# A change to a kernel

A Trainium2 kernel in raw Bass. Each change is traced through the code before it is run; then its result is given, and at the end why.

## The inputs

The reference program's inputs, by name, type and shape:

~~~text
x: float32 [16, 128, 128]
cond_8: float32 [16, 8]
L0_cond_W_base: float32 [128, 128]
L0_cond_b_base: float32 [128]
L0_cond_As: float32 [8, 16, 128]
L0_cond_Bs: float32 [8, 128, 16]
L0_attn_Wq: float32 [128, 128]
L0_attn_Wk: float32 [128, 128]
L0_attn_Wv: float32 [128, 128]
L0_attn_Wg: float32 [128, 128]
L0_attn_Wo: float32 [128, 128]
L0_attn_gamma: float32 [128]
L0_attn_beta: float32 [128]
L0_cond2_W_up: float32 [8, 256, 128]
L0_cond2_b_up: float32 [8, 256]
L0_cond2_W_gate: float32 [8, 256, 128]
L0_cond2_b_gate: float32 [8, 256]
L0_cond2_W_down: float32 [8, 128, 256]
L0_cond2_b_down: float32 [8, 128]
L0_ffn_router_w: float32 [8, 128]
L0_ffn_w1: float32 [8, 512, 128]
L0_ffn_b1: float32 [8, 512]
L0_ffn_w2: float32 [8, 128, 512]
L0_ffn_b2: float32 [8, 128]
~~~

## The kernel

This version passes the check below. Parts that the changes do not touch are left out, as marked.

~~~python
from contextlib import ExitStack
import numpy as np
import concourse.bass as bass
from concourse import mybir
F32 = mybir.dt.float32
BF16 = mybir.dt.bfloat16
I32 = mybir.dt.int32
U32 = mybir.dt.uint32
ALU = mybir.AluOpType
ACT = mybir.ActivationFunctionType
AX_X = mybir.AxisListType.X
P = 128
NB = 16
E = 8
NH = 16
GB = 4
NG = NB // GB
GT = GB * P
NT = NB * P
H2 = 256
FF = 512
FC = FF // P
TOPK = 2
LN_EPS = 1e-5
LORA_SCALE = 2.0
ROW = P + 2
REGION = NT + P
DUMMY = E * REGION
JOBS = (NT * TOPK + E * (P - 1)) // P
RING = 3
NOWHERE = 1 << 20
BUG, BDO, B2O, NBIAS = 0, E * 2 * H2, E * (2 * H2 + P), E * (2 * H2 + 2 * P)
C_BEFORE = P + E * 32
C_RANKS = C_BEFORE + P
C_ROUTER = C_RANKS + 2 * E
C_COLS = C_ROUTER + E
C_BIAS = C_COLS + 3
SMALL = C_BIAS + NBIAS // P
assert JOBS % RING == 0
def adaln_attn_ffn_kernel(nc, xT, w_first, w_rest, w_upgate, w_down, w_1, w_2, small, cond_row, cond_T,
                          dest, job_no, out):
    v_rows = nc.dram_tensor("v_rows", [NG, P, GT], F32).ap()
    bias_rows = nc.dram_tensor("bias_rows", [3, NBIAS], BF16).ap()
    routed = nc.dram_tensor("routed", [DUMMY + P, ROW], F32).ap()
    mixed = nc.dram_tensor("mixed", [TOPK * NT, P], F32).ap()
    with ExitStack() as ctx:
        def sb(name, shape, dt=F32):
            return ctx.enter_context(nc.sbuf_tensor(name, shape, dt))
        def sem(name):
            return ctx.enter_context(nc.semaphore(name))
        x_sb = sb("x_sb", [P, NT])
        wf = sb("wf", [P, 2 * P])
        wr = sb("wr", [P, 6 * P])
        wug = sb("wug", [P, E * 2 * H2])
        wd = sb("wd", [P, E * 2 * P])
        w1j = sb("w1j", [P, RING, FF + FC])
        w2 = sb("w2", [P, E * FC * P])
        crow_w = sb("crow_w", [1, NB, E])
        ccol = sb("ccol", [P, NB])
# ... lines 60 to 62 left out
        brow = sb("brow", [P, NBIAS], BF16)
        small_sb = sb("small_sb", [P, SMALL])
        ident = small_sb[:, 0:P]
        sel = small_sb[:, P:P + E * 32].rearrange("p (e c) -> p e c", e=E)
        bef_f = small_sb[:, C_BEFORE:C_BEFORE + P]
        rk = small_sb[:, C_RANKS:C_RANKS + 2 * E].rearrange("p (a e) -> p a e", a=2)
        wrt = small_sb[:, C_ROUTER:C_ROUTER + E]
        cols = small_sb[:, C_COLS:C_COLS + 3]
        b_in = small_sb[:, C_BIAS:SMALL]
        bef = sb("bef", [P, P], BF16)
        ones = sb("ones", [P, P], BF16)
        dst = sb("dst", [P, NB, TOPK], U32)
# ... lines 75 to 80 left out
        prod = sb("prod", [P, E, GT])
# ... lines 82 to 89 left out
        x1T = sb("x1T", [P, GT])
        cmax = sb("cmax", [1, NB])
        ceq = sb("ceq", [1, NB, E])
        crk = sb("crk", [1, NB])
        cexp = sb("cexp", [1, NB], I32)
        silu_sb = sb("silu_sb", [P, 2, H2])
        hid = sb("hid", [P, 2, H2])
        hidT = sb("hidT", [P, 2, H2])
        c_sb = sb("c_sb", [P, GT])
        cT = sb("cT", [P, GT])
        rows = sb("rows", [P, GB, TOPK, ROW])
        x1 = sb("x1", [P, NB, P])
        lg = sb("lg", [P, GB, E])
        lg2 = sb("lg2", [P, GB, E])
# ... lines 104 to 111 left out
        wdiff = sb("wdiff", [P, GB])
        M = sb("M", [P, GB, E], BF16)
        Mpre = sb("Mpre", [P, GB + 1, E], BF16)
        slot_f = sb("slot_f", [P, TOPK, GB])
        slot = sb("slot", [P, TOPK, GB], U32)
        cnt = sb("cnt", [1, E])
        ctiles = sb("ctiles", [1, E])
        cmp16 = sb("cmp16", [1, E, NB])
# ... lines 120 to 127 left out
        jwex = sb("jwex", [1, JOBS], I32)
# ... lines 129 to 131 left out
        late = state[:, :, :, :].rearrange("p g e t -> p (g e t)")
# ... lines 133 to 148 left out
        bank = [ctx.enter_context(nc.psum_tensor(f"bank{i}", [P, GT], F32)) for i in range(8)]
        B_XC, B_HK, B_A, B_Q, B_Y = bank[0:5]
        B_ROW, B_W = bank[5:7], bank[7]
        J_H, J_X, J_O = bank[0:3], bank[3], bank[4:7]
        names = """s_x0 s_x s_wf s_wr s_cond s_small s_crow s_late s_ugd s_w2 s_bias_out s_bias_rows s_pad s_padrow s_vst s_scatter s_out
            ones_ready brow_zero before_ready bias_split expert_ready ccol_ready
            pe_h pe_xc pe_v pe_k pe_g pe_q pe_y pe_yt pe_zt pe_o
            act_hs act_xc act_v act_k act_a act_y act_sd act_zn
# ... lines 157 to 161 left out
        S = {n: sem(n) for n in names}
        s_vload = [sem(f"s_vload{e}") for e in range(E)]
        s_job = [sem(f"s_job{r}") for r in range(RING)]
        s_put_idx = [sem(f"s_put_idx{r}") for r in range(RING)]
        s_put_res = [sem(f"s_put_res{r}") for r in range(RING)]
        s_put = [sem(f"s_put{r}") for r in range(RING)]
        s_w1j = [sem(f"s_w1j{r}") for r in range(RING)]
        s_y = [sem(f"s_y{g}") for g in range(NG)]
        block = ctx.enter_context(nc.Block())
        def grp(g):
            return bass.ds(g * GT, GT)
        def pad_experts(eng, half):
            eng.wait_ge(S["pads_ready"], 1)
            with eng.Fori(half * (E // 2), (half + 1) * (E // 2)) as e:
                r = eng.value_load(padr[0:1, bass.ds(e, 1)], min_val=0, max_val=DUMMY - P)
                eng.dma_start(routed[bass.ds(r, P), :], pad[:, :]).then_inc(S["s_padrow"], 16)
        def load_results(eng, k, y):
            for r in range(RING):
# ... lines 180 to 184 left out
        def _(sp):
            sp.dma_start(wf[:, :], w_first).then_inc(S["s_wf"], 16)
            sp.dma_start(x_sb[:, 0:GT], xT[:, 0:GT]).then_inc(S["s_x0"], 16)
            sp.dma_start(wr[:, :], w_rest).then_inc(S["s_wr"], 16)
            sp.dma_start(x_sb[:, GT:NT], xT[:, GT:NT]).then_inc(S["s_x"], 16)
            sp.dma_start(wug[:, :], w_upgate).then_inc(S["s_ugd"], 16)
            sp.dma_start(wd[:, :], w_down).then_inc(S["s_ugd"], 16)
            def spread_v(g, used):
                sp.wait_ge(S["act_v"], g + 1)
                sp.dma_start(v_rows[bass.ds(g, 1), :, :].rearrange("g p t -> p (g t)"), v_sb[:, :]).then_inc(S["s_vst"], 16)
                sp.wait_ge(S["s_vst"], g * 16 + 16)
                for e in range(E):
                    if used is not None:
                        sp.wait_ge(S["prod_ready"], used * E + e + 1)
                    src = v_rows[bass.ds(g, 1), :, :].rearrange("g (h e) t -> (g h) e t", e=E)[:, e, :]
                    sp.dma_start(state[:, bass.ds(g % 2, 1), e, :].rearrange("p g t -> p (g t)"),
                                 src.unsqueeze(1).broadcast_to([NH, E, GT])).then_inc(s_vload[e], 16)
            spread_v(0, None)
            spread_v(1, None)
            sp.dma_start(w2[:, :], w_2).then_inc(S["s_w2"], 16)
            def rows_sent(n):
                sp.wait_ge(S["s_scatter"], n * (16 * GB * TOPK))
                sp.sem_inc(S["rows_free"], 1)
            spread_v(2, 0)
            with sp.Fori(1, NG - 2) as g:
                spread_v(g + 2, g)
                rows_sent(g)
            rows_sent(NG - 2)
            rows_sent(NG - 1)
            sp.wait_ge(S["s_pad"], 3)
            sp.dma_start(routed[DUMMY:DUMMY + P, :], pad[:, :]).then_inc(S["s_padrow"], 16)
            pad_experts(sp, 0)
            def load_weights(j, r, used):
                e = sp.value_load(jwex[0:1, bass.ds(j, 1)], min_val=0, max_val=E - 1)
                if used is not None:
                    sp.wait_ge(S["gelu_done"], used)
                sp.dma_start(w1j[:, r, :], w_1[bass.ds(e, 1), :, :].rearrange("e p f -> p (e f)")).then_inc(s_w1j[r], 16)
            def load_rows(j, r, free):
                row = sp.value_load(jrow[0:1, bass.ds(j, 1)], min_val=0, max_val=DUMMY)
                if free is not None:
                    sp.wait_ge(S["jin_free"], free)
                sp.dma_start(jin[:, r, :], routed[bass.ds(row, P), :]).then_inc(s_job[r], 16)
            sp.wait_ge(S["jobs_ready"], 1)
            for r in range(RING):
                load_weights(r, r, None)
            sp.wait_ge(S["s_padrow"], 16 * (E + 1))
            sp.wait_ge(S["s_scatter"], 16 * NB * TOPK)
            for r in range(RING):
                load_rows(r, r, None)
            with sp.Fori(0, JOBS // RING - 1) as t:
# ... lines 235 to 244 left out
        def _(pool):
# ... lines 246 to 252 left out
            def key_value(g):
                half = g % 2 if isinstance(g, int) else pool.snap(g % 2)
                pool.wait_ge(S["act_k"], g + 1)
                for e in range(E):
                    pool.wait_ge(s_vload[e], g * 16 + 16)
                    st = state[:, bass.ds(half, 1), e, :].rearrange("p g t -> p (g t)")
                    pool.tensor_tensor(st, st, k_sb[:, grp(g)], ALU.mult).then_inc(S["kv_ready"], 1)
            def scatter(groups):
                pool.wait_ge(S["brow_zero"], 1)
                pool.wait_ge(S["slot_ready"], groups)
                pool.wait_ge(S["rows_ready"], groups)
                for i in range(GB):
                    for k in range(TOPK):
                        pool.indirect_dma_start(
                            out=routed, out_offset=bass.IndirectOffsetOnAxis(ap=slot[:, k, i:i + 1], axis=0),
                            in_=rows[:, i, k, :], in_offset=None,
                            bounds_check=DUMMY - 1, oob_is_err=False).then_inc(S["s_scatter"], 16)
            pool.wait_ge(S["s_bias_out"], 16)
            pool.wait_ge(S["brow_zero"], 1)
            pool.dma_start(brow[0:3, :], bias_rows).then_inc(S["s_bias_rows"], 16)
            for g in range(3):
                key_value(g)
            with pool.Fori(1, NG - 2) as g:
                key_value(g + 2)
                scatter(g)
            for n in range(NG - 2, NG + 1):
                scatter(n)
            with pool.Fori(1, JOBS // RING + 1) as n:
                for r in range(RING):
                    pool.wait_ge(S["brow_zero"], 1)
# ... lines 283 to 289 left out
        def _(act):
# ... lines 291 to 321 left out
            def root(g):
                act.wait_ge(S["var_ready"], g + 1)
                act.activation(sd[:, :], var[:, :], ACT.Sqrt).then_inc(S["act_sd"], 1)
            def take_z(g):
                act.wait_ge(S["pe_zt"], g + 1)
                act.activation(zn[:, :], B_Y[:, :], ACT.Identity, bias=cols[:, 2:3], scale=cols[:, 1:2]).then_inc(S["act_zn"], 1)
            def silu(g, n):
                act.wait_ge(S["pe_ug"], g * GB + n + 1)
                act.activation(silu_sb[:, n % 2, :], B_ROW[n % 2][:, 0:H2], ACT.Silu).then_inc(S["silu_done"], 1)
            def take_hidT(g, n):
                act.wait_ge(S["pe_ht"], g * GB + n + 1)
                act.activation(hidT[:, n % 2, :], B_ROW[n % 2][:, 0:H2], ACT.Copy).then_inc(S["hidT_ready"], 1)
            def take_c(g, n):
                act.wait_ge(S["pe_c"], g * GB + n + 1)
                act.activation(c_sb[:, n * P:(n + 1) * P], B_ROW[n % 2][:, 0:P], ACT.Copy).then_inc(S["c_ready"], 1)
            def take_cT(g):
                act.wait_ge(S["pe_ct"], g + 1)
                act.activation(cT[:, :], B_W[:, :], ACT.Copy).then_inc(S["cT_ready"], 1)
            def take_x1(g):
                act.wait_ge(S["pe_x1"], g + 1)
                act.activation(x1[:, bass.ds(g * GB, GB), :].rearrange("p b d -> p (b d)"),
                               B_Y[:, :], ACT.Copy).then_inc(S["x1_copied"], 1)
            def row_values(g):
                act.wait_ge(S["c_ready"], g * GB + GB)
                act.wait_ge(S["rows_free"], g + 1)
                for k in range(TOPK):
                    act.activation(rows[:, :, k, 0:P], c_sb[:, :].rearrange("p (b d) -> p b d", d=P), ACT.Copy)
            def row_weights(g):
                act.wait_ge(S["wdiff_ready"], g + 1)
                for k in range(TOPK):
                    last = act.activation(rows[:, :, k, P + 1:ROW].rearrange("p b o -> p (b o)"), wdiff[:, :],
                                          ACT.Sigmoid, scale=1.0 if k == 1 else -1.0)
                last.then_inc(S["rows_ready"], 1)
            def step(g, first, recurs, ahead):
                if recurs:
                    gate(g + 1)
# ... lines 358 to 387 left out
            act.sem_inc(S["rows_free"], 1)
# ... lines 389 to 396 left out
            with act.Fori(1, NG - 2) as g:
                step(g, False, True, True)
            step(NG - 2, False, True, False)
            step(NG - 1, False, False, False)
            for n in range(2, GB):
                take_hidT(NG - 1, n)
            for n in range(2, GB):
                take_c(NG - 1, n)
            take_cT(NG - 1)
            row_values(NG - 1)
            row_weights(NG - 1)
            act.wait_ge(S["s_pad"], 3)
            pad_experts(act, 1)
            def gelu(j, r, used):
                act.wait_ge(S["pe_jh"], j + 1)
                if used is not None:
                    act.wait_ge(S["pe_jo"], used)
                for c in range(FC):
                    last = act.activation(actT[:, r, c * P:(c + 1) * P], J_H[r][:, c * P:(c + 1) * P], ACT.Gelu,
                                          bias=w1j[:, r, FF + c:FF + c + 1])
                last.then_inc(S["gelu_done"], 1)
            for r in range(RING):
                gelu(r, r, None)
            with act.Fori(1, JOBS // RING) as t:
                for r in range(RING):
# ... lines 422 to 424 left out
        def _(dve):
            def chain(name, base):
                done = [base]
                def link(ins):
                    done[0] = done[0] + 1
                    ins.then_inc(S[name], 1)
                    dve.wait_ge(S[name], done[0])
                return link
# ... lines 433 to 459 left out
                    dve.tensor_tensor(prod[:, e, :], st, B_Q[:, :], ALU.mult).then_inc(S["prod_ready"], 1)
# ... lines 461 to 466 left out
            def units(g, lo, hi):
                for e in range(lo, hi):
                    if e < E:
                        unit(g, False, e)
                    unit(g, True, e - 1)
            NORM_LINKS, ROUTE_LINKS = 2, 17
# ... lines 473 to 484 left out
            def norm_apply(g, link):
# ... lines 486 to 490 left out
                last.then_inc(S["z_ready"], 1)
            def residual(g):
                dve.wait_ge(S["pe_o"], g + 1)
                dve.tensor_tensor(x1T[:, :], x_sb[:, grp(g)], B_Y[:, :], ALU.add).then_inc(S["x1_ready"], 1)
            def hidden(g, n):
                dve.wait_ge(S["silu_done"], g * GB + n + 1)
                dve.tensor_tensor(hid[:, n % 2, :], silu_sb[:, n % 2, :], B_ROW[n % 2][:, H2:2 * H2],
                                  ALU.mult).then_inc(S["hid_ready"], 1)
            def spread(ap):
                return ap.unsqueeze(2).broadcast_to([P, GB, E])
            def route(g, link):
                dve.wait_ge(S["pe_l"], g + 1)
                dve.tensor_copy(lg[:, :, :].rearrange("p b e -> p (b e)"), B_W[:, 0:GB * E]).then_inc(S["lg_copied"], 1)
                dve.wait_ge(S["lg_copied"], g + 1)
                for scores, most, onehot in ((lg, m1, oh1), (lg2, m2, oh2)):
                    link(dve.reduce_max(most[:, :], scores[:, :, :], AX_X))
                    link(dve.tensor_tensor(eq[:, :, :], scores[:, :, :], spread(most[:, :]), ALU.is_equal))
                    link(dve.tensor_tensor(eq[:, :, :], eq[:, :, :], rk[:, 0:1, :].broadcast_to([P, GB, E]), ALU.mult))
                    link(dve.reduce_max(rr[:, :], eq[:, :, :], AX_X))
                    link(dve.tensor_tensor(onehot[:, :, :], rk[:, 0:1, :].broadcast_to([P, GB, E]), spread(rr[:, :]), ALU.is_equal))
                    if scores is lg:
                        link(dve.scalar_tensor_tensor(lg2[:, :, :].rearrange("p b e -> p (b e)"),
                                                      oh1[:, :, :].rearrange("p b e -> p (b e)"), -3.0e38,
                                                      lg[:, :, :].rearrange("p b e -> p (b e)"), ALU.mult, ALU.add))
            def choose(g, link):
                dve.tensor_tensor(wdiff[:, :], m2[:, :], m1[:, :], ALU.subtract).then_inc(S["wdiff_ready"], 1)
                dve.tensor_tensor(M[:, :, :], oh1[:, :, :], oh2[:, :, :], ALU.add)
                link(dve.tensor_copy(Mpre[:, 0, :], Mpre[:, GB, :]))
                for i in range(GB):
                    ins = dve.tensor_tensor(Mpre[:, i + 1, :], Mpre[:, i, :], M[:, i, :], ALU.add)
                    if i < GB - 1:
                        link(ins)
                    else:
                        ins.then_inc(S["chosen"], 1)
            def place(g, link):
                dve.wait_ge(S["pe_rank"], g + 1)
                dve.tensor_tensor(rank[:, :, :], B_W[:, 0:GB * E].rearrange("p (b e) -> p b e", e=E),
                                  rk[:, 1:2, :].broadcast_to([P, GB, E]), ALU.add).then_inc(S["placed"], 1)
                dve.wait_ge(S["placed"], g + 1)
                dve.tensor_tensor(pick[:, 0, :, :], rank[:, :, :], oh1[:, :, :], ALU.mult)
                link(dve.tensor_tensor(pick[:, 1, :, :], rank[:, :, :], oh2[:, :, :], ALU.mult))
                link(dve.reduce_sum(slot_f[:, :, :], pick[:, :, :, :], AX_X))
                dve.wait_ge(S["rows_free"], g + 1)
                dve.tensor_copy(rows[:, :, :, P:P + 1].bitcast(U32).rearrange("p b k o -> p b (k o)"),
                                dst[:, bass.ds(g * GB, GB), :])
                dve.tensor_copy(slot[:, :, :], slot_f[:, :, :]).then_inc(S["slot_ready"], 1)
            def step(g, first, recurs):
                norm_link = chain("norm_chain", g * NORM_LINKS)
                route_link = chain("route_chain", (g - 1) * ROUTE_LINKS)
# ... lines 540 to 556 left out
                    choose(g - 1, route_link)
                hidden(g, 1)
                if recurs:
                    units(g + 1, 5, 7)
                if not first:
                    place(g - 1, route_link)
                if recurs:
                    units(g + 1, 7, E + 1)
            start_states(0)
            units(0, 1, E + 1)
            dve.wait_ge(S["s_late"], 32)
            step(0, True, True)
            with dve.Fori(1, NG - 1) as g:
                step(g, False, True)
            step(NG - 1, False, False)
            route_link = chain("route_chain", (NG - 1) * ROUTE_LINKS)
            hidden(NG - 1, 2)
            hidden(NG - 1, 3)
            route(NG - 1, route_link)
            choose(NG - 1, route_link)
            place(NG - 1, route_link)
            dve.wait_ge(S["pe_cnt"], 1)
            link(dve.tensor_copy(cnt[:, :], B_W[0:1, 0:E]))
            link(dve.tensor_tensor(padf[:, :], cnt[:, :], rk[0:1, 1, :], ALU.add))
# ... lines 581 to 596 left out
            dve.tensor_scalar(jwex[:, :], jex[:, :], float(E - 1), None, ALU.min).then_inc(S["jobs_ready"], 1)
# ... lines 598 to 630 left out
        def _(pe):
            def w(k):
                return wr[:, k * P:(k + 1) * P]
# ... lines 634 to 641 left out
            def project_vk(g, which):
                if which == 0:
                    pe.wait_ge(S["act_xc"], g + 1)
                    pe.matmul(B_XC[:, :], w(1), xc[:, :], start=True, stop=True).then_inc(S["pe_v"], 1)
                else:
                    pe.matmul(B_HK[:, :], w(2), xc[:, :], start=True, stop=True).then_inc(S["pe_k"], 1)
            def gate_q(g):
                pe.wait_ge(S["prod_ready"], g * E)
                pe.matmul(B_A[:, :], w(3), xc[:, :], start=True, stop=True).then_inc(S["pe_g"], 1)
                pe.matmul(B_Q[:, :], w(4), xc[:, :], start=True, stop=True).then_inc(S["pe_q"], 1)
            def reduce_y(g, first):
                if not first:
                    pe.wait_ge(S["x1_copied"], g)
                for r in range(2):
                    pe.wait_ge(S["prod_ready"], g * E + 4 * (r + 1))
                    for j in range(4):
                        e = 4 * r + j
                        last = pe.matmul(B_Y[32 * j:32 * j + 32, :], sel[:, e, :], prod[:, e, :],
                                         start=(r == 0), stop=(r == 1))
                last.then_inc(S["pe_y"], 1)
            def up_gate(g, n):
                if n >= 2:
                    pe.wait_ge(S["c_ready"], g * GB + n - 1)
                e = pe.value_load(cexp[0:1, bass.ds(g * GB + n, 1)], min_val=0, max_val=E - 1)
                pe.matmul(B_ROW[n % 2][:, :], x1T[:, n * P:(n + 1) * P], wug[:, bass.ds(e * (2 * H2), 2 * H2)],
                          start=True, stop=False)
                pe.matmul(B_ROW[n % 2][:, :], ones[:, :], brow[:, bass.ds(e * (2 * H2) + BUG, 2 * H2)],
                          start=False, stop=True).then_inc(S["pe_ug"], 1)
                return e
            def hidden_T(g, n):
                pe.wait_ge(S["hid_ready"], g * GB + n + 1)
                for c in range(2):
                    last = pe.transpose(B_ROW[n % 2][:, c * P:(c + 1) * P], hid[:, n % 2, c * P:(c + 1) * P], ident)
                last.then_inc(S["pe_ht"], 1)
            def down(g, n, e):
                pe.wait_ge(S["hidT_ready"], g * GB + n + 1)
                for c in range(2):
                    pe.matmul(B_ROW[n % 2][:, 0:P], hidT[:, n % 2, c * P:(c + 1) * P],
                              wd[:, bass.ds(e * (2 * P) + c * P, P)], start=(c == 0), stop=False)
                pe.matmul(B_ROW[n % 2][:, 0:P], ones[:, :], brow[:, bass.ds(e * P + BDO, P)],
                          start=False, stop=True).then_inc(S["pe_c"], 1)
            def c_T(g):
                for n in range(GB):
                    pe.wait_ge(S["c_ready"], g * GB + n + 1)
                    last = pe.transpose(B_W[:, n * P:(n + 1) * P], c_sb[:, n * P:(n + 1) * P], ident)
                last.then_inc(S["pe_ct"], 1)
            def logits(g):
                pe.wait_ge(S["cT_ready"], g + 1)
                for n in range(GB):
                    last = pe.matmul(B_W[:, n * E:(n + 1) * E], cT[:, n * P:(n + 1) * P], wrt[:, :],
                                     start=(n == 0), stop=(n == GB - 1), skip_group_check=True)
                last.then_inc(S["pe_l"], 1)
            def x1_rows(g):
                for n in range(GB):
                    last = pe.transpose(B_Y[:, n * P:(n + 1) * P], x1T[:, n * P:(n + 1) * P], ident)
                last.then_inc(S["pe_x1"], 1)
            def ranks_of(g):
                pe.wait_ge(S["lg_copied"], g + 1)
                pe.wait_ge(S["chosen"], g + 1)
                pe.matmul(B_W[:, 0:GB * E], bef[:, :], M[:, :, :].rearrange("p b e -> p (b e)"), start=True, stop=False)
                pe.matmul(B_W[:, 0:GB * E], ones[:, :], Mpre[:, 0:GB, :].rearrange("p b e -> p (b e)"),
                          start=False, stop=True).then_inc(S["pe_rank"], 1)
# ... lines 704 to 713 left out
            def mix_heads(g):
                pe.wait_ge(S["act_zn"], g + 1)
                pe.matmul(B_Y[:, :], w(5), zn[:, :], start=True, stop=True).then_inc(S["pe_o"], 1)
            def step(g, first, recurs, ahead, late):
                if recurs:
                    gate_q(g + 1)
                reduce_y(g, first)
                if not first:
                    hidden_T(g - 1, 2)
                    hidden_T(g - 1, 3)
# ... lines 724 to 738 left out
                mix_heads(g)
                if ahead:
                    project_vk(g + 2, 1)
                pe.wait_ge(S["x1_ready"], g + 1)
                reg = [up_gate(g, n) for n in range(2)]
                x1_rows(g)
                if not first:
                    ranks_of(g - 1)
                for n in range(2):
                    hidden_T(g, n)
                for n in range(2):
                    down(g, n, reg[n])
                for n in range(2, GB):
                    up_gate(g, n)
            pe.wait_ge(S["s_wf"], 16)
            pe.wait_ge(S["s_x0"], 16)
            project_h(0)
            pe.wait_ge(S["s_wr"], 16)
# ... lines 757 to 763 left out
            project_vk(1, 0)
            project_vk(1, 1)
            pe.wait_ge(S["s_small"], 16)
            pe.wait_ge(S["s_ugd"], 16 * 2)
            pe.wait_ge(S["s_bias_rows"], 16)
            pe.wait_ge(S["expert_ready"], 1)
            pe.wait_ge(S["ones_ready"], 1)
            pe.wait_ge(S["before_ready"], 1)
            def late_experts(g):
                return {n: pe.value_load(cexp[0:1, bass.ds(g * GB + n, 1)], min_val=0, max_val=E - 1) for n in (2, 3)}
            step(0, True, True, True, None)
            with pe.Fori(1, NG - 2) as g:
                step(g, False, True, True, late_experts(g - 1))
            step(NG - 2, False, True, False, late_experts(NG - 3))
            step(NG - 1, False, False, False, late_experts(NG - 2))
            late = late_experts(NG - 1)
            for n in range(2, GB):
                hidden_T(NG - 1, n)
            for n in range(2, GB):
                down(NG - 1, n, late[n])
            c_T(NG - 1)
            logits(NG - 1)
            ranks_of(NG - 1)
            pe.wait_ge(S["placed"], NG)
            pe.matmul(B_W[:, 0:E], ones[:, :], Mpre[:, GB, :], start=True, stop=True).then_inc(S["pe_cnt"], 1)
            def job_in(j, r, n):
                pe.wait_ge(s_job[r], n * 16 + 16)
# ... lines 791 to 837 left out
def kernel(x, cond_8, L0_cond_W_base, L0_cond_b_base, L0_cond_As, L0_cond_Bs, L0_attn_Wq, L0_attn_Wk, L0_attn_Wv,
# ... lines 839 to 846 left out
    arrays = {
# ... lines 848 to 850 left out
                                  a(L0_attn_Wg).T, a(L0_attn_Wq).T, a(L0_attn_Wo).T[yrow]], axis=1),
        "w_upgate": np.concatenate([a(L0_cond2_W_up), a(L0_cond2_W_gate)], axis=1).transpose(2, 0, 1).reshape(P, -1),
        "w_down": a(L0_cond2_W_down).reshape(E, P, 2, P).transpose(3, 0, 2, 1).reshape(P, -1),
        "w_1": np.concatenate([a(L0_ffn_w1).transpose(0, 2, 1), a(L0_ffn_b1).reshape(E, FC, P).transpose(0, 2, 1)], axis=2),
        "w_2": a(L0_ffn_w2).reshape(E, P, FC, P).transpose(3, 0, 2, 1).reshape(P, -1),
        "cond_row": a(cond_8).reshape(1, -1),
        "cond_T": a(cond_8).T,
# ... lines 858 to 861 left out
    ranks = np.tile(np.concatenate([E - np.arange(E), REGION * np.arange(E)]).astype(np.float32), (P, 1))
    columns = np.stack([a(L0_cond_b_base), a(L0_attn_gamma)[yrow], a(L0_attn_beta)[yrow]], axis=1)
    biases = np.concatenate([np.concatenate([a(L0_cond2_b_up), a(L0_cond2_b_gate)], axis=1).reshape(-1),
                             a(L0_cond2_b_down).reshape(-1),
                             a(L0_ffn_b2).reshape(-1)]).reshape(P, -1)
    arrays["small"] = np.concatenate([np.eye(P, dtype=np.float32), select.reshape(P, -1),
                                      np.triu(np.ones((P, P), np.float32), 1), ranks, a(L0_ffn_router_w).T,
                                      columns, biases], axis=1)
    row = np.arange(NB)
    arrays["dest"] = (GB * at[:, None, None] + (row // GB * GT + row % GB)[None, :, None]
                      + NT * np.arange(TOPK)[None, None, :]).astype(np.uint32).reshape(P, -1)
# ... lines 873 to 875 left out
    aps = {k: nc.dram_tensor(k, list(v.shape), mybir.dt.from_np(v.dtype), kind="ExternalInput").ap()
           for k, v in arrays.items()}
    out = nc.dram_tensor("out", [NB, P, P], F32, kind="ExternalOutput").ap()
# ... lines 879 to 882 left out
~~~

## The check

Each version is built for the chip and then run in the instruction-level simulator with its race detector on. The run must end, and the outputs must be finite and agree with the reference within bounds. A version can fail by a data race, a semaphore race, a deadlock, NaN or inf, wrong values, a read of memory that it has not written, or a refusal by the build. The simulator fills memory that was never written with NaN and refuses most reads of bytes that still belong to an earlier tile.

## Change 1, to the kernel above

~~~diff
--- before.py
+++ after.py
@@ -34,7 +34,8 @@
 C_RANKS = C_BEFORE + P
 C_ROUTER = C_RANKS + 2 * E
 C_COLS = C_ROUTER + E
-C_BIAS = C_COLS + 3
+C_B1 = C_COLS + 3
+C_BIAS = C_B1 + E * FC
 SMALL = C_BIAS + NBIAS // P
 assert JOBS % RING == 0
 def adaln_attn_ffn_kernel(nc, xT, w_first, w_rest, w_upgate, w_down, w_1, w_2, small, cond_row, cond_T,
@@ -53,7 +54,7 @@
         wr = sb("wr", [P, 6 * P])
         wug = sb("wug", [P, E * 2 * H2])
         wd = sb("wd", [P, E * 2 * P])
-        w1j = sb("w1j", [P, RING, FF + FC])
+        w1j = sb("w1j", [P, RING, FF])
         w2 = sb("w2", [P, E * FC * P])
         crow_w = sb("crow_w", [1, NB, E])
         ccol = sb("ccol", [P, NB])
@@ -68,6 +69,7 @@
         rk = small_sb[:, C_RANKS:C_RANKS + 2 * E].rearrange("p (a e) -> p a e", a=2)
         wrt = small_sb[:, C_ROUTER:C_ROUTER + E]
         cols = small_sb[:, C_COLS:C_COLS + 3]
+        b1 = small_sb[:, C_B1:C_B1 + E * FC]
         b_in = small_sb[:, C_BIAS:SMALL]
         bef = sb("bef", [P, P], BF16)
         ones = sb("ones", [P, P], BF16)
@@ -92,12 +94,12 @@
         ceq = sb("ceq", [1, NB, E])
         crk = sb("crk", [1, NB])
         cexp = sb("cexp", [1, NB], I32)
-        silu_sb = sb("silu_sb", [P, 2, H2])
-        hid = sb("hid", [P, 2, H2])
-        hidT = sb("hidT", [P, 2, H2])
+        silu_sb = sb("silu_sb", [P, GB, H2])
+        hid = sb("hid", [P, GB, H2])
+        hidT = sb("hidT", [P, GB, H2])
         c_sb = sb("c_sb", [P, GT])
         cT = sb("cT", [P, GT])
-        rows = sb("rows", [P, GB, TOPK, ROW])
+        rows = sb("rows", [P, 2, GB, TOPK, ROW])
         x1 = sb("x1", [P, NB, P])
         lg = sb("lg", [P, GB, E])
         lg2 = sb("lg2", [P, GB, E])
@@ -113,7 +115,7 @@
         M = sb("M", [P, GB, E], BF16)
         Mpre = sb("Mpre", [P, GB + 1, E], BF16)
         slot_f = sb("slot_f", [P, TOPK, GB])
-        slot = sb("slot", [P, TOPK, GB], U32)
+        slot = sb("slot", [P, 2, TOPK, GB], U32)
         cnt = sb("cnt", [1, E])
         ctiles = sb("ctiles", [1, E])
         cmp16 = sb("cmp16", [1, E, NB])
@@ -150,7 +152,7 @@
         B_XC, B_HK, B_A, B_Q, B_Y = bank[0:5]
         B_ROW, B_W = bank[5:7], bank[7]
         J_H, J_X, J_O = bank[0:3], bank[3], bank[4:7]
-        names = """s_x0 s_x s_wf s_wr s_cond s_small s_crow s_late s_ugd s_w2 s_bias_out s_bias_rows s_pad s_padrow s_vst s_scatter s_out
+        names = """s_x0 s_x s_wf s_wr s_cond s_small s_crow s_late s_ugd s_w2 s_bias_out s_bias_rows s_pad s_padrow s_vst s_out
             ones_ready brow_zero before_ready bias_split expert_ready ccol_ready
             pe_h pe_xc pe_v pe_k pe_g pe_q pe_y pe_yt pe_zt pe_o
             act_hs act_xc act_v act_k act_a act_y act_sd act_zn
@@ -165,11 +167,21 @@
         s_put_idx = [sem(f"s_put_idx{r}") for r in range(RING)]
         s_put_res = [sem(f"s_put_res{r}") for r in range(RING)]
         s_put = [sem(f"s_put{r}") for r in range(RING)]
+        s_scatter = [sem(f"s_scatter{b}") for b in range(2)]
         s_w1j = [sem(f"s_w1j{r}") for r in range(RING)]
         s_y = [sem(f"s_y{g}") for g in range(NG)]
         block = ctx.enter_context(nc.Block())
         def grp(g):
             return bass.ds(g * GT, GT)
+        def row_place(n, last):
+            return ((B_ROW + [B_A, B_Q])[n], n) if last else (B_ROW[n % 2], n % 2)
+        def side(g):
+            return (NG - 1 - g) % 2 if isinstance(g, int) and g >= NG - 3 else 1
+        def rows_sent_before(eng, g):
+            if not isinstance(g, int):
+                eng.wait_ge(S["rows_free"], g + 1)
+            elif g >= NG - 2:
+                eng.wait_ge(S["rows_free"], g)
         def pad_experts(eng, half):
             eng.wait_ge(S["pads_ready"], 1)
             with eng.Fori(half * (E // 2), (half + 1) * (E // 2)) as e:
@@ -187,8 +199,6 @@
             sp.dma_start(x_sb[:, 0:GT], xT[:, 0:GT]).then_inc(S["s_x0"], 16)
             sp.dma_start(wr[:, :], w_rest).then_inc(S["s_wr"], 16)
             sp.dma_start(x_sb[:, GT:NT], xT[:, GT:NT]).then_inc(S["s_x"], 16)
-            sp.dma_start(wug[:, :], w_upgate).then_inc(S["s_ugd"], 16)
-            sp.dma_start(wd[:, :], w_down).then_inc(S["s_ugd"], 16)
             def spread_v(g, used):
                 sp.wait_ge(S["act_v"], g + 1)
                 sp.dma_start(v_rows[bass.ds(g, 1), :, :].rearrange("g p t -> p (g t)"), v_sb[:, :]).then_inc(S["s_vst"], 16)
@@ -201,23 +211,24 @@
                                  src.unsqueeze(1).broadcast_to([NH, E, GT])).then_inc(s_vload[e], 16)
             spread_v(0, None)
             spread_v(1, None)
+            sp.dma_start(wug[:, :], w_upgate).then_inc(S["s_ugd"], 16)
+            sp.dma_start(wd[:, :], w_down).then_inc(S["s_ugd"], 16)
             sp.dma_start(w2[:, :], w_2).then_inc(S["s_w2"], 16)
-            def rows_sent(n):
-                sp.wait_ge(S["s_scatter"], n * (16 * GB * TOPK))
+            def rows_sent(b, n):
+                sp.wait_ge(s_scatter[b], n * (16 * GB * TOPK))
                 sp.sem_inc(S["rows_free"], 1)
             spread_v(2, 0)
             with sp.Fori(1, NG - 2) as g:
                 spread_v(g + 2, g)
-                rows_sent(g)
-            rows_sent(NG - 2)
-            rows_sent(NG - 1)
+                rows_sent(1, g)
+            rows_sent(0, 1)
             sp.wait_ge(S["s_pad"], 3)
             sp.dma_start(routed[DUMMY:DUMMY + P, :], pad[:, :]).then_inc(S["s_padrow"], 16)
             pad_experts(sp, 0)
             def load_weights(j, r, used):
                 e = sp.value_load(jwex[0:1, bass.ds(j, 1)], min_val=0, max_val=E - 1)
                 if used is not None:
-                    sp.wait_ge(S["gelu_done"], used)
+                    sp.wait_ge(S["pe_jh"], used)
                 sp.dma_start(w1j[:, r, :], w_1[bass.ds(e, 1), :, :].rearrange("e p f -> p (e f)")).then_inc(s_w1j[r], 16)
             def load_rows(j, r, free):
                 row = sp.value_load(jrow[0:1, bass.ds(j, 1)], min_val=0, max_val=DUMMY)
@@ -228,7 +239,8 @@
             for r in range(RING):
                 load_weights(r, r, None)
             sp.wait_ge(S["s_padrow"], 16 * (E + 1))
-            sp.wait_ge(S["s_scatter"], 16 * NB * TOPK)
+            sp.wait_ge(s_scatter[0], 2 * (16 * GB * TOPK))
+            sp.wait_ge(s_scatter[1], (NG - 2) * (16 * GB * TOPK))
             for r in range(RING):
                 load_rows(r, r, None)
             with sp.Fori(0, JOBS // RING - 1) as t:
@@ -257,16 +269,16 @@
                     pool.wait_ge(s_vload[e], g * 16 + 16)
                     st = state[:, bass.ds(half, 1), e, :].rearrange("p g t -> p (g t)")
                     pool.tensor_tensor(st, st, k_sb[:, grp(g)], ALU.mult).then_inc(S["kv_ready"], 1)
-            def scatter(groups):
+            def scatter(groups, b):
                 pool.wait_ge(S["brow_zero"], 1)
                 pool.wait_ge(S["slot_ready"], groups)
                 pool.wait_ge(S["rows_ready"], groups)
                 for i in range(GB):
                     for k in range(TOPK):
                         pool.indirect_dma_start(
-                            out=routed, out_offset=bass.IndirectOffsetOnAxis(ap=slot[:, k, i:i + 1], axis=0),
-                            in_=rows[:, i, k, :], in_offset=None,
-                            bounds_check=DUMMY - 1, oob_is_err=False).then_inc(S["s_scatter"], 16)
+                            out=routed, out_offset=bass.IndirectOffsetOnAxis(ap=slot[:, b, k, i:i + 1], axis=0),
+                            in_=rows[:, b, i, k, :], in_offset=None,
+                            bounds_check=DUMMY - 1, oob_is_err=False).then_inc(s_scatter[b], 16)
             pool.wait_ge(S["s_bias_out"], 16)
             pool.wait_ge(S["brow_zero"], 1)
             pool.dma_start(brow[0:3, :], bias_rows).then_inc(S["s_bias_rows"], 16)
@@ -274,9 +286,9 @@
                 key_value(g)
             with pool.Fori(1, NG - 2) as g:
                 key_value(g + 2)
-                scatter(g)
+                scatter(g, 1)
             for n in range(NG - 2, NG + 1):
-                scatter(n)
+                scatter(n, side(n - 1))
             with pool.Fori(1, JOBS // RING + 1) as n:
                 for r in range(RING):
                     pool.wait_ge(S["brow_zero"], 1)
@@ -325,15 +337,18 @@
             def take_z(g):
                 act.wait_ge(S["pe_zt"], g + 1)
                 act.activation(zn[:, :], B_Y[:, :], ACT.Identity, bias=cols[:, 2:3], scale=cols[:, 1:2]).then_inc(S["act_zn"], 1)
-            def silu(g, n):
+            def silu(g, n, last=False):
+                bank, r = row_place(n, last)
                 act.wait_ge(S["pe_ug"], g * GB + n + 1)
-                act.activation(silu_sb[:, n % 2, :], B_ROW[n % 2][:, 0:H2], ACT.Silu).then_inc(S["silu_done"], 1)
-            def take_hidT(g, n):
+                act.activation(silu_sb[:, r, :], bank[:, 0:H2], ACT.Silu).then_inc(S["silu_done"], 1)
+            def take_hidT(g, n, last=False):
+                bank, r = row_place(n, last)
                 act.wait_ge(S["pe_ht"], g * GB + n + 1)
-                act.activation(hidT[:, n % 2, :], B_ROW[n % 2][:, 0:H2], ACT.Copy).then_inc(S["hidT_ready"], 1)
-            def take_c(g, n):
+                act.activation(hidT[:, r, :], bank[:, 0:H2], ACT.Copy).then_inc(S["hidT_ready"], 1)
+            def take_c(g, n, last=False):
+                bank, r = row_place(n, last)
                 act.wait_ge(S["pe_c"], g * GB + n + 1)
-                act.activation(c_sb[:, n * P:(n + 1) * P], B_ROW[n % 2][:, 0:P], ACT.Copy).then_inc(S["c_ready"], 1)
+                act.activation(c_sb[:, n * P:(n + 1) * P], bank[:, 0:P], ACT.Copy).then_inc(S["c_ready"], 1)
             def take_cT(g):
                 act.wait_ge(S["pe_ct"], g + 1)
                 act.activation(cT[:, :], B_W[:, :], ACT.Copy).then_inc(S["cT_ready"], 1)
@@ -343,13 +358,13 @@
                                B_Y[:, :], ACT.Copy).then_inc(S["x1_copied"], 1)
             def row_values(g):
                 act.wait_ge(S["c_ready"], g * GB + GB)
-                act.wait_ge(S["rows_free"], g + 1)
+                rows_sent_before(act, g)
                 for k in range(TOPK):
-                    act.activation(rows[:, :, k, 0:P], c_sb[:, :].rearrange("p (b d) -> p b d", d=P), ACT.Copy)
+                    act.activation(rows[:, side(g), :, k, 0:P], c_sb[:, :].rearrange("p (b d) -> p b d", d=P), ACT.Copy)
             def row_weights(g):
                 act.wait_ge(S["wdiff_ready"], g + 1)
                 for k in range(TOPK):
-                    last = act.activation(rows[:, :, k, P + 1:ROW].rearrange("p b o -> p (b o)"), wdiff[:, :],
+                    last = act.activation(rows[:, side(g), :, k, P + 1:ROW].rearrange("p b o -> p (b o)"), wdiff[:, :],
                                           ACT.Sigmoid, scale=1.0 if k == 1 else -1.0)
                 last.then_inc(S["rows_ready"], 1)
             def step(g, first, recurs, ahead):
@@ -397,24 +412,42 @@
             with act.Fori(1, NG - 2) as g:
                 step(g, False, True, True)
             step(NG - 2, False, True, False)
-            step(NG - 1, False, False, False)
+            g = NG - 1
+            take_y(g)
             for n in range(2, GB):
-                take_hidT(NG - 1, n)
+                take_hidT(g - 1, n)
             for n in range(2, GB):
-                take_c(NG - 1, n)
-            take_cT(NG - 1)
-            row_values(NG - 1)
-            row_weights(NG - 1)
+                take_c(g - 1, n)
+            root(g)
+            take_cT(g - 1)
+            take_z(g)
+            row_values(g - 1)
+            for n in range(GB):
+                silu(g, n, True)
+                if n >= 2:
+                    take_hidT(g, n - 2, True)
+            for n in range(2, GB):
+                take_hidT(g, n, True)
+                take_c(g, n - 2, True)
+            row_weights(g - 1)
+            for n in range(2, GB):
+                take_c(g, n, True)
+            take_cT(g)
+            row_values(g)
+            row_weights(g)
+            take_x1(g)
             act.wait_ge(S["s_pad"], 3)
             pad_experts(act, 1)
             def gelu(j, r, used):
+                e = act.value_load(jwex[0:1, bass.ds(j, 1)], min_val=0, max_val=E - 1)
                 act.wait_ge(S["pe_jh"], j + 1)
                 if used is not None:
                     act.wait_ge(S["pe_jo"], used)
                 for c in range(FC):
                     last = act.activation(actT[:, r, c * P:(c + 1) * P], J_H[r][:, c * P:(c + 1) * P], ACT.Gelu,
-                                          bias=w1j[:, r, FF + c:FF + c + 1])
+                                          bias=b1[:, bass.ds(e * FC + c, 1)])
                 last.then_inc(S["gelu_done"], 1)
+            act.wait_ge(S["jobs_ready"], 1)
             for r in range(RING):
                 gelu(r, r, None)
             with act.Fori(1, JOBS // RING) as t:
@@ -492,9 +525,10 @@
             def residual(g):
                 dve.wait_ge(S["pe_o"], g + 1)
                 dve.tensor_tensor(x1T[:, :], x_sb[:, grp(g)], B_Y[:, :], ALU.add).then_inc(S["x1_ready"], 1)
-            def hidden(g, n):
+            def hidden(g, n, last=False):
+                bank, r = row_place(n, last)
                 dve.wait_ge(S["silu_done"], g * GB + n + 1)
-                dve.tensor_tensor(hid[:, n % 2, :], silu_sb[:, n % 2, :], B_ROW[n % 2][:, H2:2 * H2],
+                dve.tensor_tensor(hid[:, r, :], silu_sb[:, r, :], bank[:, H2:2 * H2],
                                   ALU.mult).then_inc(S["hid_ready"], 1)
             def spread(ap):
                 return ap.unsqueeze(2).broadcast_to([P, GB, E])
@@ -530,10 +564,10 @@
                 dve.tensor_tensor(pick[:, 0, :, :], rank[:, :, :], oh1[:, :, :], ALU.mult)
                 link(dve.tensor_tensor(pick[:, 1, :, :], rank[:, :, :], oh2[:, :, :], ALU.mult))
                 link(dve.reduce_sum(slot_f[:, :, :], pick[:, :, :, :], AX_X))
-                dve.wait_ge(S["rows_free"], g + 1)
-                dve.tensor_copy(rows[:, :, :, P:P + 1].bitcast(U32).rearrange("p b k o -> p b (k o)"),
+                rows_sent_before(dve, g)
+                dve.tensor_copy(rows[:, side(g), :, :, P:P + 1].bitcast(U32).rearrange("p b k o -> p b (k o)"),
                                 dst[:, bass.ds(g * GB, GB), :])
-                dve.tensor_copy(slot[:, :, :], slot_f[:, :, :]).then_inc(S["slot_ready"], 1)
+                dve.tensor_copy(slot[:, side(g), :, :], slot_f[:, :, :]).then_inc(S["slot_ready"], 1)
             def step(g, first, recurs):
                 norm_link = chain("norm_chain", g * NORM_LINKS)
                 route_link = chain("route_chain", (g - 1) * ROUTE_LINKS)
@@ -557,24 +591,33 @@
                     choose(g - 1, route_link)
                 hidden(g, 1)
                 if recurs:
-                    units(g + 1, 5, 7)
+                    units(g + 1, 5, E + 1)
                 if not first:
                     place(g - 1, route_link)
-                if recurs:
-                    units(g + 1, 7, E + 1)
             start_states(0)
             units(0, 1, E + 1)
             dve.wait_ge(S["s_late"], 32)
             step(0, True, True)
-            with dve.Fori(1, NG - 1) as g:
+            with dve.Fori(1, NG - 2) as g:
                 step(g, False, True)
-            step(NG - 1, False, False)
-            route_link = chain("route_chain", (NG - 1) * ROUTE_LINKS)
-            hidden(NG - 1, 2)
-            hidden(NG - 1, 3)
-            route(NG - 1, route_link)
-            choose(NG - 1, route_link)
-            place(NG - 1, route_link)
+            step(NG - 2, False, True)
+            g = NG - 1
+            norm_link = chain("norm_chain", g * NORM_LINKS)
+            route_link = chain("route_chain", (g - 1) * ROUTE_LINKS)
+            hidden(g - 1, 2)
+            hidden(g - 1, 3)
+            norm_stats(g, norm_link)
+            norm_apply(g, norm_link)
+            route(g - 1, route_link)
+            choose(g - 1, route_link)
+            residual(g)
+            place(g - 1, route_link)
+            for n in range(GB):
+                hidden(g, n, True)
+            route_link = chain("route_chain", g * ROUTE_LINKS)
+            route(g, route_link)
+            choose(g, route_link)
+            place(g, route_link)
             dve.wait_ge(S["pe_cnt"], 1)
             link(dve.tensor_copy(cnt[:, :], B_W[0:1, 0:E]))
             link(dve.tensor_tensor(padf[:, :], cnt[:, :], rk[0:1, 1, :], ALU.add))
@@ -649,36 +692,39 @@
                 pe.wait_ge(S["prod_ready"], g * E)
                 pe.matmul(B_A[:, :], w(3), xc[:, :], start=True, stop=True).then_inc(S["pe_g"], 1)
                 pe.matmul(B_Q[:, :], w(4), xc[:, :], start=True, stop=True).then_inc(S["pe_q"], 1)
-            def reduce_y(g, first):
-                if not first:
+            def reduce_y(g, r, first):
+                if r == 0 and not first:
                     pe.wait_ge(S["x1_copied"], g)
-                for r in range(2):
-                    pe.wait_ge(S["prod_ready"], g * E + 4 * (r + 1))
-                    for j in range(4):
-                        e = 4 * r + j
-                        last = pe.matmul(B_Y[32 * j:32 * j + 32, :], sel[:, e, :], prod[:, e, :],
-                                         start=(r == 0), stop=(r == 1))
-                last.then_inc(S["pe_y"], 1)
-            def up_gate(g, n):
-                if n >= 2:
+                pe.wait_ge(S["prod_ready"], g * E + 4 * (r + 1))
+                for j in range(4):
+                    e = 4 * r + j
+                    last = pe.matmul(B_Y[32 * j:32 * j + 32, :], sel[:, e, :], prod[:, e, :],
+                                     start=(r == 0), stop=(r == 1))
+                if r == 1:
+                    last.then_inc(S["pe_y"], 1)
+            def up_gate(g, n, last=False):
+                bank, r = row_place(n, last)
+                if n >= 2 and not last:
                     pe.wait_ge(S["c_ready"], g * GB + n - 1)
                 e = pe.value_load(cexp[0:1, bass.ds(g * GB + n, 1)], min_val=0, max_val=E - 1)
-                pe.matmul(B_ROW[n % 2][:, :], x1T[:, n * P:(n + 1) * P], wug[:, bass.ds(e * (2 * H2), 2 * H2)],
+                pe.matmul(bank[:, :], x1T[:, n * P:(n + 1) * P], wug[:, bass.ds(e * (2 * H2), 2 * H2)],
                           start=True, stop=False)
-                pe.matmul(B_ROW[n % 2][:, :], ones[:, :], brow[:, bass.ds(e * (2 * H2) + BUG, 2 * H2)],
+                pe.matmul(bank[:, :], ones[:, :], brow[:, bass.ds(e * (2 * H2) + BUG, 2 * H2)],
                           start=False, stop=True).then_inc(S["pe_ug"], 1)
                 return e
-            def hidden_T(g, n):
+            def hidden_T(g, n, last=False):
+                bank, r = row_place(n, last)
                 pe.wait_ge(S["hid_ready"], g * GB + n + 1)
                 for c in range(2):
-                    last = pe.transpose(B_ROW[n % 2][:, c * P:(c + 1) * P], hid[:, n % 2, c * P:(c + 1) * P], ident)
-                last.then_inc(S["pe_ht"], 1)
-            def down(g, n, e):
+                    ins = pe.transpose(bank[:, c * P:(c + 1) * P], hid[:, r, c * P:(c + 1) * P], ident)
+                ins.then_inc(S["pe_ht"], 1)
+            def down(g, n, e, last=False):
+                bank, r = row_place(n, last)
                 pe.wait_ge(S["hidT_ready"], g * GB + n + 1)
                 for c in range(2):
-                    pe.matmul(B_ROW[n % 2][:, 0:P], hidT[:, n % 2, c * P:(c + 1) * P],
+                    pe.matmul(bank[:, 0:P], hidT[:, r, c * P:(c + 1) * P],
                               wd[:, bass.ds(e * (2 * P) + c * P, P)], start=(c == 0), stop=False)
-                pe.matmul(B_ROW[n % 2][:, 0:P], ones[:, :], brow[:, bass.ds(e * P + BDO, P)],
+                pe.matmul(bank[:, 0:P], ones[:, :], brow[:, bass.ds(e * P + BDO, P)],
                           start=False, stop=True).then_inc(S["pe_c"], 1)
             def c_T(g):
                 for n in range(GB):
@@ -717,7 +763,7 @@
             def step(g, first, recurs, ahead, late):
                 if recurs:
                     gate_q(g + 1)
-                reduce_y(g, first)
+                reduce_y(g, 1, first)
                 if not first:
                     hidden_T(g - 1, 2)
                     hidden_T(g - 1, 3)
@@ -739,6 +785,9 @@
                 mix_heads(g)
                 if ahead:
                     project_vk(g + 2, 1)
+                if first:
+                    pe.wait_ge(S["s_ugd"], 16 * 2)
+                    pe.wait_ge(S["s_bias_rows"], 16)
                 pe.wait_ge(S["x1_ready"], g + 1)
                 reg = [up_gate(g, n) for n in range(2)]
                 x1_rows(g)
@@ -748,6 +797,8 @@
                     hidden_T(g, n)
                 for n in range(2):
                     down(g, n, reg[n])
+                if recurs:
+                    reduce_y(g + 1, 0, False)
                 for n in range(2, GB):
                     up_gate(g, n)
             pe.wait_ge(S["s_wf"], 16)
@@ -764,26 +815,45 @@
             project_vk(1, 0)
             project_vk(1, 1)
             pe.wait_ge(S["s_small"], 16)
-            pe.wait_ge(S["s_ugd"], 16 * 2)
-            pe.wait_ge(S["s_bias_rows"], 16)
             pe.wait_ge(S["expert_ready"], 1)
             pe.wait_ge(S["ones_ready"], 1)
             pe.wait_ge(S["before_ready"], 1)
             def late_experts(g):
                 return {n: pe.value_load(cexp[0:1, bass.ds(g * GB + n, 1)], min_val=0, max_val=E - 1) for n in (2, 3)}
+            reduce_y(0, 0, True)
             step(0, True, True, True, None)
             with pe.Fori(1, NG - 2) as g:
                 step(g, False, True, True, late_experts(g - 1))
             step(NG - 2, False, True, False, late_experts(NG - 3))
-            step(NG - 1, False, False, False, late_experts(NG - 2))
-            late = late_experts(NG - 1)
+            g = NG - 1
+            late = late_experts(g - 1)
+            reduce_y(g, 1, False)
             for n in range(2, GB):
-                hidden_T(NG - 1, n)
+                hidden_T(g - 1, n)
+            y_T(g)
             for n in range(2, GB):
-                down(NG - 1, n, late[n])
-            c_T(NG - 1)
-            logits(NG - 1)
-            ranks_of(NG - 1)
+                down(g - 1, n, late[n])
+            c_T(g - 1)
+            logits(g - 1)
+            z_T(g)
+            mix_heads(g)
+            pe.wait_ge(S["x1_ready"], g + 1)
+            reg = []
+            for n in range(GB):
+                reg.append(up_gate(g, n, True))
+                if n == 0:
+                    ranks_of(g - 1)
+                if n >= 2:
+                    hidden_T(g, n - 2, True)
+            for n in range(2, GB):
+                hidden_T(g, n, True)
+                down(g, n - 2, reg[n - 2], True)
+            for n in range(2, GB):
+                down(g, n, reg[n], True)
+            c_T(g)
+            x1_rows(g)
+            logits(g)
+            ranks_of(g)
             pe.wait_ge(S["placed"], NG)
             pe.matmul(B_W[:, 0:E], ones[:, :], Mpre[:, GB, :], start=True, stop=True).then_inc(S["pe_cnt"], 1)
             def job_in(j, r, n):
@@ -851,7 +921,7 @@
                                   a(L0_attn_Wg).T, a(L0_attn_Wq).T, a(L0_attn_Wo).T[yrow]], axis=1),
         "w_upgate": np.concatenate([a(L0_cond2_W_up), a(L0_cond2_W_gate)], axis=1).transpose(2, 0, 1).reshape(P, -1),
         "w_down": a(L0_cond2_W_down).reshape(E, P, 2, P).transpose(3, 0, 2, 1).reshape(P, -1),
-        "w_1": np.concatenate([a(L0_ffn_w1).transpose(0, 2, 1), a(L0_ffn_b1).reshape(E, FC, P).transpose(0, 2, 1)], axis=2),
+        "w_1": a(L0_ffn_w1).transpose(0, 2, 1),
         "w_2": a(L0_ffn_w2).reshape(E, P, FC, P).transpose(3, 0, 2, 1).reshape(P, -1),
         "cond_row": a(cond_8).reshape(1, -1),
         "cond_T": a(cond_8).T,
@@ -866,7 +936,7 @@
                              a(L0_ffn_b2).reshape(-1)]).reshape(P, -1)
     arrays["small"] = np.concatenate([np.eye(P, dtype=np.float32), select.reshape(P, -1),
                                       np.triu(np.ones((P, P), np.float32), 1), ranks, a(L0_ffn_router_w).T,
-                                      columns, biases], axis=1)
+                                      columns, a(L0_ffn_b1).reshape(E * FC, P).T, biases], axis=1)
     row = np.arange(NB)
     arrays["dest"] = (GB * at[:, None, None] + (row // GB * GT + row % GB)[None, :, None]
                       + NT * np.arange(TOPK)[None, None, :]).astype(np.uint32).reshape(P, -1)
~~~

### Trace

1. Hunks in diff order.
 - Constants: `C_B1` goes before `C_BIAS`; `small` gains 32 columns.
 - Buffers: `w1j` loses its bias columns; `silu_sb`, `hid`, `hidT` grow to 4 places; `rows` and `slot` to 2 sides.
 - Semaphores: `S["s_scatter"]` becomes `s_scatter[0..1]`. Helpers `row_place`, `side`, `rows_sent_before` are new.
 - SP: `wug`/`wd` loads move later; `rows_sent` takes a side; `load_weights` waits on `pe_jh`.
 - Pool: `scatter(n, b)`.
 - ACT: row helpers, an unrolled last group, `gelu` with `b1`.
 - DVE: `place` after all units, loop shortened, unrolled last group.
 - PE: `reduce_y` split into halves, `s_ugd`/`s_bias_rows` waits moved, unrolled last group using `B_A`, `B_Q`.
 - Host: `w_1` and `small` layouts.

2. Do the writers and the scatter agree on sides? NG = 4. A loop value or int 0 gives side 1; int 1 gives (3-1)%2 = 0; 2 gives 1; 3 gives 0. `Fori(1, NG - 2)` has the single trip g = 1, so the loop's group is 0, side 1. Pool: `scatter(g, 1)` is group 0, then n = 2, 3, 4 give `side(1..3)` = 0, 1, 0. DVE's `place` takes group 0 in the loop, 1 in `step(NG - 2, ...)`, then 2 and 3. ACT's tail has `row_values(2)` and `(3)`. All agree.

3. Can side 1 be rewritten for group 2 before group 0 is sent? `rows_free` gets 1 from `act.sem_inc`, 2 after `s_scatter[1]` ≥ 128 (8 DMAs of 16), 3 after `s_scatter[0]` ≥ 128. Group 2 waits for 2, group 3 for 3, group 1 meets an unused side. Group 2's increments of `s_scatter[1]` need `rows_ready` 3, which needs `rows_free` 2, hence SP's wait already passed. The same holds for side 0. Each 128 therefore comes only from its own eight DMAs. SP finally waits for 256 on both: groups 1, 3 and groups 0, 2. No semaphore race.

4. Pads may now go out while group 2 scatters, where SP formerly held until three groups were sent. `pads_ready` comes from DVE work with the final counts. The old code already left group 3 unordered with both pad halves and with the `DUMMY` write; pad rows begin past each expert's tokens, and slots stay below `DUMMY`. The lines computing `padr` are left out but unchanged, so the written rows remain disjoint.

5. Split `reduce_y`. Half 0 of g+1 runs at the end of PE `step(g)`: it waits `x1_copied` ≥ g+1, then `prod_ready` ≥ 8(g+1)+4. Products: DVE's units before `hidden(g, 1)` reach e = 4, whose `unit(g, True, e - 1)` gives product 3, four in all; PE has already passed `hidden_T(g, 1)`. Does anything write `B_Y` between the halves? Only `up_gate` (banks 5, 6) and `gate_q` (banks 2, 3). The Trainium skill's PSUM page says `first_mm` clears only its bank × quadrants, so half 1 adds correctly. Earlier readers of `B_Y` are covered by `x1_ready` and `x1_copied`.

6. Can that `x1_copied` wait deadlock? PE has issued `x1_rows(g)` earlier. A cycle needs ACT to place `take_x1(g)` after `silu(g, 2)`, since `up_gate(g, 2)` now follows the wait. ACT's step body is left out, so this order cannot be read; it is the residual risk. For g = 0, half 0 waits `prod_ready` 4, supplied by `units(0, 1, E + 1)`, with `sel` behind `s_small`.

7. Startup loads. `wug`, `wd` follow `spread_v(1)`, which needs `act_v` 2; PE issues `project_vk(1, 0)` before its `s_ugd` wait. The wait precedes the first `up_gate`. The two DMAs sharing `s_ugd` are awaited at the full 32. No cycle.

8. Last group, waits by hand, g = 3. PE's `down(2, n)` needs ACT `take_hidT(2, n)`, ahead of `root`. `root` needs DVE statistics; `take_cT(2)` needs `pe_ct` 3, ahead of PE's `z_T`. DVE `route(2)` gets `pe_l` 3 before PE's `z_T`; `residual(3)` gets `pe_o` 4. `place(2)` needs `pe_rank` 3: PE runs `up_gate(3, 0)` then `ranks_of(2)`, with `x1_ready` 4 and `chosen` 3 already posted. ACT `silu` 0, 1, 2 need `pe_ug` 13, 14, 15, all before `hidden_T(3, 0)`. ACT `take_hidT(3, 0)` then allows PE's later `down(3, 0)`. ACT alternates `take_hidT` 2, `take_c` 0, `take_hidT` 3, `take_c` 1, in PE's order. The tail drains.

9. Banks. `row_place` gives banks 5, 6, 2, 3. Bank 2: the gate's read precedes ACT's `take_z(3)`, whose `act_zn` 4 PE awaited. Bank 3: DVE's products precede `x1_ready` 4. Banks 5, 6: `c_T(2)` awaited `c_ready` 12. `B_W`: `place(2)` waits `placed` 3 before `hidden(3, 0)`, and PE reaches `c_T(3)` only through `hid_ready`. `J_O[0]` is bank 4, read late by `take_x1(3)`; the down result needs `gelu_done`, later on ACT. The bias ordering inside `job_down` is left out.

10. SBUF reuse. `silu_sb[0]` is rewritten after `pe_ug` 13, behind PE's `hid_ready` 11. `hid[0]` is rewritten after `pe_o` 4, behind `hidden_T(2, 2)`. `hidT[0]` follows `pe_ht` 13, behind `down(2, 2)`. `wdiff`: `choose(3)` needs `pe_l` 4, which needs `take_cT(3)`, placed after `row_weights(2)`; the Trainium skill's PSUM page calls the ScalarE queue strict FIFO. `c_sb` is rewritten after `pe_ct` 3.

11. Chains. Route links are 11 + 4 + 2 = 17, bases 34 and 51; the norm base is 6, after three groups of 2. They match.

12. FFN bias. Host columns `reshape(E * FC, P).T` give column e·4+c, placed between `columns` and `biases` as `C_B1` says. `jwex` is clamped to 7, and ACT waits `jobs_ready` before `value_load`. The [P, 1] bias operand is the form ScalarE takes. `w1j` is read only by PE now, so `pe_jh` suffices for its reload; `gelu_done` still precedes a job's down matmul. The piece of `small` that brings `b1` is loaded in left-out lines.

13. Space. Growth is 6144 + 4160 + 32 + 128 − 48 = 10416 bytes per partition. Several buffers are left out, so no total can be formed; the printed large ones stay well short of 208 KiB.

14. No printed line yields a fault. The riskiest new access is the last group's use of `B_A` and `B_Q`, closed by `pe.wait_ge(S["x1_ready"], g + 1)` behind `act_zn`. Next is the early `x1_copied` wait, dependent on an unseen order. The forecast is a pass.

Verdict before the run: it passes the check (chance of passing: 84 in 100).

### Result

The version passed the check.

## Why change 1 passed

A near version failed with a semaphore race:

~~~text
SemaphoreRace: Pool (I-509) increments semaphore 115:s_scatter from 128 to 144 and is not ordered after SP (I-125)'s wait for it >= 128, which can be met by Pool (I-480) (incremented it to 16), Pool (I-483) (incremented it to 32), Pool (I-486) (incremented it to 48), Pool (I-489) (incremented it to 64), Pool (I-492) (incremented it to 80), Pool (I-495) (incremented it to 96), Pool (I-498) (incremented it to 112), Pool (I-501) (incremented it to 128) and also by Pool (I-483) (incremented it to 32), Pool (I-486) (incremented it to 48), Pool (I-489) (incremented it to 64), Pool (I-492) (incremented it to 80), Pool (I-495) (incremented it to 96), Pool (I-498) (incremented it to 112), Pool (I-501 [cut]
~~~

From that version to this one:

~~~diff
--- before.py
+++ after.py
@@ -153,5 +153,5 @@
         B_ROW, B_W = bank[5:7], bank[7]
         J_H, J_X, J_O = bank[0:3], bank[3], bank[4:7]
-        names = """s_x0 s_x s_wf s_wr s_cond s_small s_crow s_late s_ugd s_w2 s_bias_out s_bias_rows s_pad s_padrow s_vst s_scatter s_out
+        names = """s_x0 s_x s_wf s_wr s_cond s_small s_crow s_late s_ugd s_w2 s_bias_out s_bias_rows s_pad s_padrow s_vst s_out
             ones_ready brow_zero before_ready bias_split expert_ready ccol_ready
             pe_h pe_xc pe_v pe_k pe_g pe_q pe_y pe_yt pe_zt pe_o
@@ -168,4 +168,5 @@
         s_put_res = [sem(f"s_put_res{r}") for r in range(RING)]
         s_put = [sem(f"s_put{r}") for r in range(RING)]
+        s_scatter = [sem(f"s_scatter{b}") for b in range(2)]
         s_w1j = [sem(f"s_w1j{r}") for r in range(RING)]
         s_y = [sem(f"s_y{g}") for g in range(NG)]
@@ -214,13 +215,12 @@
             sp.dma_start(wd[:, :], w_down).then_inc(S["s_ugd"], 16)
             sp.dma_start(w2[:, :], w_2).then_inc(S["s_w2"], 16)
-            def rows_sent(n):
-                sp.wait_ge(S["s_scatter"], n * (16 * GB * TOPK))
+            def rows_sent(b, n):
+                sp.wait_ge(s_scatter[b], n * (16 * GB * TOPK))
                 sp.sem_inc(S["rows_free"], 1)
             spread_v(2, 0)
             with sp.Fori(1, NG - 2) as g:
                 spread_v(g + 2, g)
-                rows_sent(g)
-            rows_sent(NG - 2)
-            rows_sent(NG - 1)
+                rows_sent(1, g)
+            rows_sent(0, 1)
             sp.wait_ge(S["s_pad"], 3)
             sp.dma_start(routed[DUMMY:DUMMY + P, :], pad[:, :]).then_inc(S["s_padrow"], 16)
@@ -240,5 +240,6 @@
                 load_weights(r, r, None)
             sp.wait_ge(S["s_padrow"], 16 * (E + 1))
-            sp.wait_ge(S["s_scatter"], 16 * NB * TOPK)
+            sp.wait_ge(s_scatter[0], 2 * (16 * GB * TOPK))
+            sp.wait_ge(s_scatter[1], (NG - 2) * (16 * GB * TOPK))
             for r in range(RING):
                 load_rows(r, r, None)
@@ -278,5 +279,5 @@
                             out=routed, out_offset=bass.IndirectOffsetOnAxis(ap=slot[:, b, k, i:i + 1], axis=0),
                             in_=rows[:, b, i, k, :], in_offset=None,
-                            bounds_check=DUMMY - 1, oob_is_err=False).then_inc(S["s_scatter"], 16)
+                            bounds_check=DUMMY - 1, oob_is_err=False).then_inc(s_scatter[b], 16)
             pool.wait_ge(S["s_bias_out"], 16)
             pool.wait_ge(S["brow_zero"], 1)
~~~

The likeliest break was the count of sent rows. `rows` and `slot` now have two sides, and `rows_sent_before` makes group 1 wait for nothing, so its scatter may run while group 0's DMAs are in flight.

In the near version all of them incremented `S["s_scatter"]`. SP's wait for 128 could be met by group 0's eight increments, or by a second set, which the message begins at I-483, without I-480. The message is cut before that set's eighth increment, which must be a later one, since 128 takes eight. I-509 then takes the count from 128 to 144 with nothing ordering it after that wait, or after all the increments that met it. SP could free side 1 while one of its rows was still being read.

Here `.then_inc(s_scatter[b], 16)` and `sp.wait_ge(s_scatter[b], n * (16 * GB * TOPK))` count each side alone. Group 0 alone can bring `s_scatter[1]` to 128. Group 2, next on that side, needs `rows_free` 2, which SP gives only after that wait; group 3 likewise needs 3, given after `rows_sent(0, 1)`.

In the first kernel one semaphore was enough because every group waited for `rows_free` of g + 1, so group 1 could not start before SP's wait for 128.

The deciding rule comes from the message. The Trainium skill's DMA page agrees: with two DMAs in flight on one semaphore, the later one's completions can fill the earlier one's count.

On a chip. No chip run of this version is shown, and a pass in the simulator leaves that open.

The trace in hindsight. The forecast was right. Step 3 decided it: it derives 128 per side from that group's own eight DMAs, and shows that group 2 needs `rows_free` 2 and group 3 needs 3. Recounted, the final waits of 256, the 17 route links and the 10416 bytes of growth all agree with the code.

Step 6 left the ACT order around `take_x1` open; the pass settles that it does not deadlock in the simulator. Step 9 relied on unseen lines for the gate's read of bank 2 and for `job_down`. Step 4's claim that pad rows lie past the tokens rests on left-out lines. Step 13 could form no total, and the build found room.

To carry over. When a buffer is doubled and the wait for its first reuse is dropped, check that each wait on its DMA semaphore can be met by only one set of DMAs, that half's own among them, and that the next increments on it are ordered after that wait or after the increments it counts.
